# A change to a kernel

A Trainium2 kernel in Tile for eight cores. Each change is traced through the code before it is run; then its result is given, and at the end why.

## The inputs

From the reference program:

~~~python
kernel_name = 'mk_prb_d1_jaxref_r4_9e46e3'
_drawn_inputs = setup_float32
def setup_float32(seed: int=0):
    np.random.seed(seed)
    _w = jnp.asarray
    def _L0_attn_setup():
        import jax, jax.numpy as jnp
        import numpy as np
        B, T, D, H = (2, 512, 256, 16)
        key = jax.random.key(0)
        k0, k1, k2, k3 = jax.random.split(key, 4)
        s = 0.02
        return {'x': jax.random.normal(k0, (B, T, D), dtype=jnp.float32), 'Wqkv': jax.random.normal(k1, (3 * D, D), dtype=jnp.float32) * s, 'Wout': jax.random.normal(k2, (D, D), dtype=jnp.float32) * s, 'bout': jax.random.normal(k3, (D,), dtype=jnp.float32) * s}
    _L0_attn_in = _L0_attn_setup()
    def _L0_ffn_setup():
        import jax, jax.numpy as jnp
        import numpy as np
        BLOCK = 16
        _GRID = jnp.array([0.0, 0.5, 1.0, 1.5, 2.0, 3.0, 4.0, 6.0], dtype=jnp.float32)
        _MID = jnp.array([0.25, 0.75, 1.25, 1.75, 2.5, 3.5, 5.0], dtype=jnp.float32)
        def fp4_quant_dequant(x):
            shape = x.shape
            xb = x.reshape(shape[:-1] + (shape[-1] // BLOCK, BLOCK))
            scale = jnp.max(jnp.abs(xb), axis=-1, keepdims=True) / 6.0
            scale = jnp.maximum(scale, jnp.float32(1e-12))
            xn = xb / scale
            idx = jnp.searchsorted(_MID, jnp.abs(xn))
            q = _GRID[idx] * jnp.sign(xn) * scale
            return q.reshape(shape)
        def fp4_linear(x, w):
            xq = fp4_quant_dequant(x)
            wq = fp4_quant_dequant(w)
            return jnp.einsum('bsk,nk->bsn', xq, wq)
        key = jax.random.key(0)
        k1, k2, k3, k4 = jax.random.split(key, 4)
        H, I = (256, 704)
        x = jax.random.normal(k1, (4, 1024, H), dtype=jnp.float32)
        w_gate = jax.random.normal(k2, (I, H), dtype=jnp.float32) * 0.02
        w_up = jax.random.normal(k3, (I, H), dtype=jnp.float32) * 0.02
        w_down = jax.random.normal(k4, (H, I), dtype=jnp.float32) * 0.02
        return {'x': x, 'w_gate': w_gate, 'w_up': w_up, 'w_down': w_down}
    _L0_ffn_in = _L0_ffn_setup()
    _d = {'L0_attn_x': _L0_attn_in['x'], 'L0_attn_Wqkv': _L0_attn_in['Wqkv'], 'L0_attn_Wout': _L0_attn_in['Wout'], 'L0_attn_bout': _L0_attn_in['bout'], 'L0_ffn_w_gate': _L0_ffn_in['w_gate'], 'L0_ffn_w_up': _L0_ffn_in['w_up'], 'L0_ffn_w_down': _L0_ffn_in['w_down']}
    _x0 = _d['L0_attn_x']
    _d['L0_attn_x'] = jax.random.normal(jax.random.fold_in(jax.random.key(0), 1), (4, 2048, 256), dtype=_x0.dtype)
    del _x0
    return _d
def setup_float32(seed=0):
    import zlib
    import numpy as np
    out = dict(_drawn_inputs(seed))
    spreads = {}
    factors = {'L0_attn_Wqkv': 8.0,
     'L0_attn_Wout': 8.0,
     'L0_attn_bout': 62.08,
     'L0_ffn_w_gate': 8.0,
     'L0_ffn_w_up': 8.0,
     'L0_ffn_w_down': 8.0}
    for name, (base, spread) in spreads.items():
        noise = np.random.default_rng([zlib.crc32(name.encode()), seed]).standard_normal(out[name].shape)
        drawn = base * np.exp(spread * noise) if base else spread * noise
        out[name] = jnp.asarray(drawn.astype(out[name].dtype))
    for name, factor in factors.items():
        out[name] = (out[name] * factor).astype(out[name].dtype)
    return out
def setup_inputs():
    return {k: jnp.asarray(v).astype(jnp.bfloat16) for k, v in setup_float32(0).items()}
~~~

## The kernel

This version passes the check below.

~~~python
import concourse.bass as bass
import concourse.tile as tile
from concourse import mybir
F32 = mybir.dt.float32
BF16 = mybir.dt.bfloat16
F16 = mybir.dt.float16
I32 = mybir.dt.int32
ACT = mybir.ActivationFunctionType
ALU = mybir.AluOpType
AX = mybir.AxisListType
ENG = mybir.EngineType
BIG = -1.0e30
ONES = 65536.0
EPS = 2.0**-84
FLOOR = 2.0**-100
TWO22 = 2.0**22
SIXTH = (1.0 / 6.0) * (1.0 + 2.0**-20)
def input_shard_spec():
    eight = ("core_a", "core_b", "hbm")
    return {
        "L0_attn_x": (("core_a", "core_b"), None, None),
        "L0_ffn_w_gate": (eight, None),
        "L0_ffn_w_up": (eight, None),
        "L0_ffn_w_down": (eight, None),
    }
def _pieces(qlo, qhi, in_order):
    pcs = []
    for m in range(qhi // 64):
        qs = max(qlo, 64 * m)
        pcs.append((m, qs, qhi - qs, 64 * m >= qlo))
    units, rest = [], list(pcs)
    while rest:
        u = [rest.pop(0)]
        left = 512 - u[0][2]
        while True:
            fit = [p for p in rest if p[2] <= left]
            if not fit:
                break
            p = max(fit, key=lambda z: z[2])
            rest.remove(p)
            u.append(p)
            left -= p[2]
        units.append(u)
    if in_order:
        units.sort(key=lambda u: max(p[0] for p in u))
    return units
def kernel(tc, ins, outs):
    nc = tc.nc
    with (
        tc.sbuf_pool(name="const", bufs=1) as const,
        tc.sbuf_pool(name="work", bufs=2) as work,
        tc.sbuf_pool(name="ppool", bufs=6) as ppool,
        tc.tile_pool(name="dram", bufs=2, space=bass.MemoryType.DRAM) as dram,
        tc.tile_pool(name="ps_s", bufs=3, space=bass.MemoryType.PSUM) as ps_s,
        tc.tile_pool(name="ps_o", bufs=1, space=bass.MemoryType.PSUM) as ps_o,
        tc.tile_pool(name="ps_m", bufs=1, space=bass.MemoryType.PSUM) as ps_m,
    ):
        with tc.manual_schedule(engines={ENG.PE, ENG.Activation, ENG.DVE, ENG.Pool}):
            _body(tc, nc, ins, outs, const, work, ppool, dram, ps_s, ps_o, ps_m)
def _body(tc, nc, ins, outs, const, work, ppool, dram, ps_s, ps_o, ps_m):
    x = ins["L0_attn_x"]
    wqkv, wout, bout = ins["L0_attn_Wqkv"], ins["L0_attn_Wout"], ins["L0_attn_bout"]
    wg, wu, wd = ins["L0_ffn_w_gate"], ins["L0_ffn_w_up"], ins["L0_ffn_w_down"]
    out = outs[0]
    rsp = nc.sync.partition_id() % 2
    xv = x[0].rearrange("(t p w) d -> w p t d", p=128, w=2)
    xo = const.tile([128, 8, 256], BF16, name="xo")
    xt = work.tile([128, 8, 256], BF16, name="xt", tag="xt", bufs=1)
    own, oth = xv[bass.ds(rsp, 1)], xv[bass.ds(1 - rsp, 1)]
    wqn = work.tile([128, 6, 256], BF16, name="wqn", tag="h", bufs=4)
    won = const.tile([128, 2, 256], BF16, name="won")
    gun = const.tile([88, 2, 256], BF16, name="gun")
    wdn = work.tile([32, 704], BF16, name="wdn", tag="h", bufs=4)
    woT = [const.tile([128, 256], BF16, name=f"woT{c}") for c in range(4)]
    nc.sync.dma_start(out=xo[:, 4:8], in_=own[0][:, 4:8])
    nc.sync.dma_start(out=xo[:, 0:1], in_=own[0][:, 0:1])
    nc.sync.dma_start(out=xt[:, 0:1], in_=oth[0][:, 0:1])
    nc.scalar.dma_start(out=wqn[:], in_=wqkv.rearrange("(n p) k -> p n k", p=128))
    nc.sync.dma_start(out=xo[:, 1:4], in_=own[0][:, 1:4])
    nc.sync.dma_start(out=xt[:, 1:8], in_=oth[0][:, 1:8])
    nc.sync.dma_start(out=gun[:, 0], in_=wg[:, :])
    nc.sync.dma_start(out=gun[:, 1], in_=wu[:, :])
    nc.sync.dma_start(out=wdn[:], in_=wd[:, :])
    nc.sync.dma_start(out=won[:], in_=wout.rearrange("(n p) k -> p n k", p=128))
    io = const.tile([128, 128], I32, name="io")
    nc.gpsimd.iota(io[:], pattern=[[1, 128]], base=0, channel_multiplier=-1)
    iop = const.tile([128, 1], I32, name="iop")
    nc.gpsimd.iota(iop[:], pattern=[[0, 1]], base=0, channel_multiplier=1)
    iod = const.tile([128, 2, 64], I32, name="iod")
    nc.gpsimd.iota(iod[:], pattern=[[-32, 2], [1, 64]], base=0, channel_multiplier=0)
    zero = const.tile([128, 1], F32, name="zero")
    nc.vector.memset(zero[:], 0.0)
    warm = const.tile([128, 1], F32, name="warm")
    nc.scalar.activation(warm[:], zero[:], ACT.Exp)
    wqT = const.tile([128, 2, 16, 32], BF16, name="wqT")
    wkT = const.tile([128, 2, 16, 32], BF16, name="wkT")
    wvT = const.tile([128, 2, 256], BF16, name="wvT")
    nc.vector.memset(wqT[:], 0.0)
    nc.vector.memset(wkT[:], 0.0)
    neghalf = const.tile([128, 16], F32, name="neghalf")
    nc.vector.memset(neghalf[:], -0.5)
    iof = const.tile([128, 128], F32, name="iof")
    nc.vector.tensor_copy(iof[:], io[:])
    idb = const.tile([128, 128], BF16, name="idb")
    idh = const.tile([128, 128], F16, name="idh")
    nc.vector.tensor_scalar(out=idb[:], in0=iof[:], scalar1=0.0, scalar2=None, op0=ALU.is_equal)
    sel = const.tile([128, 32], BF16, name="sel")
    with nc.allow_low_precision("one-hot sums"):
        nc.vector.tensor_reduce(
            out=sel[:], in_=idb[:].rearrange("p (g j) -> p j g", g=4), axis=AX.X, op=ALU.add
        )
    rowm = const.tile([128, 1], F32, name="rowm")
    nc.vector.tensor_copy(rowm[:], sel[:, 16:17])
    CLS = ((0, 2, 0.0), (2, 8, 20.0), (8, 32, 35.0), (32, 512, 50.0))
    shiftpat = const.tile([128, 512], BF16, name="shiftpat")
    for a, b, c in CLS:
        nc.vector.tensor_scalar(
            out=shiftpat[:, a:b], in0=rowm[:].to_broadcast([128, b - a]), scalar1=-4.0 * c, scalar2=None, op0=ALU.mult
        )
    shift50 = const.tile([128, 1], F32, name="shift50")
    nc.vector.tensor_copy(shift50[:], shiftpat[:, 511:512])
    vA = const.tile([128, 16, 16, 32], BF16, name="vA")
    def masks():
        nc.vector.tensor_scalar(out=iop[:], in0=iop[:], scalar1=31, scalar2=None, op0=ALU.bitwise_and)
        pmod = const.tile([128, 1], F32, name="pmod")
        nc.vector.tensor_copy(pmod[:], iop[:])
        dif = const.tile([128, 2, 64], F32, name="dif")
        nc.vector.tensor_copy(dif[:], iod[:])
        nc.vector.tensor_scalar(out=dif[:], in0=dif[:], scalar1=pmod[:], scalar2=None, op0=ALU.subtract)
        mboth = const.tile([128, 2, 2, 64], BF16, name="mboth")
        for par in range(2):
            nc.vector.tensor_scalar(
                out=mboth[:, par], in0=dif[:], scalar1=float(par), scalar2=BIG, op0=ALU.is_ge, op1=ALU.mult
            )
        nc.vector.tensor_copy(maskk[:, :, 0, :], mboth[:, 1])
        rdv = nc.vector.partition_id() % 2
        nc.vector.tensor_copy(maskk[:, :, 1, :].unsqueeze(1), mboth[:, bass.ds(rdv, 1)])
        nc.vector.tensor_copy(idh[:], idb[:])
    maskk = const.tile([128, 2, 2, 64], BF16, name="maskk")
    mv = const.tile([128, 16, 2], F32, name="mv")
    rstd = const.tile([128, 16], F32, name="rstd")
    ve = const.tile([128, 16], F32, name="ve")
    def src(s):
        return xo[:, s] if s < 8 else xt[:, s - 8]
    nmean = const.tile([128, 16], F32, name="nmean")
    def ln_stats(slots):
        prev = None
        for s in list(slots) + [None]:
            if s is not None:
                st = work.tile([128, 6], F32, name="st", bufs=4)
                nc.vector.bn_stats(out=st[:], in_=src(s))
            if prev:
                nc.vector.bn_aggr(out=mv[:, prev[0]], in_=prev[1][:])
            prev = (s, st)
    def ln_rstd(a, b, step=1):
        sl = slice(a, b, step)
        nc.vector.tensor_scalar(out=ve[:, sl], in0=mv[:, sl, 1], scalar1=1e-5, scalar2=None, op0=ALU.add)
        nc.gpsimd.tensor_tensor(out=rstd[:, sl], in0=ve[:, sl], in1=neghalf[:, sl], op=ALU.pow)
    xnT = work.tile([128, 2, 16, 2, 64], BF16, name="xnT", tag="xnT", bufs=1)
    def ln_apply(s):
        xn = work.tile([128, 256], BF16, name="xn", bufs=4)
        nc.vector.tensor_scalar(
            out=xn[:], in0=src(s), scalar1=mv[:, s, 0:1], scalar2=rstd[:, s : s + 1], op0=ALU.subtract, op1=ALU.mult
        )
        return xn
    def half(dt=F32, shape=None):
        return ps_m.tile(shape or [128, 512], dt, name="m", tag="m")
    def big():
        return ps_s.tile([128, 2, 512], F32, name="s", tag="s")
    def evac(eng, dst, srcap):
        if eng is nc.scalar:
            nc.scalar.activation(dst, srcap, ACT.Identity)
        else:
            nc.vector.tensor_copy(dst, srcap)
    def ln_transpose(banks, slots, xns, eng):
        for i, (s, xn) in enumerate(zip(slots, xns)):
            pt = banks[i // 2].bitcast(BF16).rearrange("p (a k d) -> p a k d", a=4, k=2)[:, i % 2]
            for k in range(2):
                nc.tensor.transpose(pt[:, k], xn[:, k * 128 : (k + 1) * 128], idb[:])
        for i, s in enumerate(slots):
            pt = banks[i // 2].bitcast(BF16).rearrange("p (a k d) -> p a k d", a=4, k=2)[:, i % 2]
            t, par = s % 8, s // 8
            evac(eng, xnT[:, :, 2 * t : 2 * t + 2, par, :], pt.rearrange("p k (m i) -> p k m i", m=2))
    def w_attn(which, eng):
        dst = (wqT, wkT, wvT)[which]
        pt = half(BF16, [128, 2, 256])
        for k in range(2):
            for n in range(2):
                nc.tensor.transpose(
                    pt[:, k, n * 128 : (n + 1) * 128], wqn[:, 2 * which + n, k * 128 : (k + 1) * 128], idb[:]
                )
        if which < 2:
            for k in range(2):
                evac(eng, dst[:, k, :, 0:16], pt[:, k].rearrange("p (h d) -> p h d", h=16))
        else:
            evac(eng, dst[:], pt[:])
    qT = [const.tile([128, 1024], BF16, name=f"qT{c}") for c in range(4)]
    kT = [const.tile([128, 2048], BF16, name=f"kT{c}") for c in range(4)]
    def q_mm(pq, c, g):
        for k in range(2):
            nc.tensor.matmul(
                pq, lhsT=wqT[:, k, 4 * c : 4 * c + 4, :], rhs=xnT[:, k, 8 * g : 8 * g + 8, 0, :],
                start=(k == 0), stop=(k == 1),
            )
    def q_evac(pq, c, g):
        a = 512 * g
        if g:
            nc.vector.tensor_scalar(
                out=qT[c][:, a : a + 512], in0=pq, scalar1=shift50[:], scalar2=None, op0=ALU.add
            )
        else:
            nc.vector.tensor_tensor(out=qT[c][:, 0:512], in0=pq, in1=shiftpat[:], op=ALU.add)
    def k_mm(pk, c, m0, nb):
        for k in range(2):
            nc.tensor.matmul(
                pk, lhsT=wkT[:, k, 4 * c : 4 * c + 4, :], rhs=xnT[:, k, m0 : m0 + nb],
                start=(k == 0), stop=(k == 1),
            )
    def k_evac(pk, c, m0, nb):
        nc.vector.tensor_scalar(
            out=kT[c][:, m0 * 128 : (m0 + nb) * 128], in0=pk, scalar1=rowm[:], scalar2=None, op0=ALU.add
        )
    def k_proj(c, m0, nb):
        pk = half()
        k_mm(pk[:, : nb * 128], c, m0, nb)
        k_evac(pk[:, : nb * 128], c, m0, nb)
    def q_proj(c, g):
        pq = half()
        q_mm(pq[:], c, g)
        q_evac(pq[:], c, g)
    def v_proj(m, n=2, pv=None):
        pv = half()[:] if pv is None else pv
        pv = pv.rearrange("p (m d) -> p m d", m=2)
        for j in range(n):
            for k in range(2):
                nc.tensor.matmul(pv[:, j], lhsT=xnT[:, k, m + j], rhs=wvT[:, k], start=(k == 0), stop=(k == 1))
        nc.vector.tensor_copy(vA[:, m : m + n, :, 0:16], pv[:, :n].rearrange("p m (h d) -> p m h d", h=16))
    oT = [const.tile([128, 1024], BF16, name=f"oT{c}") for c in range(4)]
    def score_offs(unit):
        offs, off = [], 0
        for p in unit:
            offs.append(off)
            off += p[2]
        return offs, off
    def scores(c, unit, offs, ss, heads):
        for (m, q0, w, masked), off in zip(unit, offs):
            for g in heads:
                r = slice(32 * g, 32 * g + 32)
                nc.tensor.matmul(
                    ss[g // 2][:, g % 2, off : off + w], lhsT=kT[c][r, m * 128 : (m + 1) * 128],
                    rhs=qT[c][r, q0 : q0 + w], start=True, stop=not masked, tile_position=(32 * g, 0),
                )
            if masked:
                for hf in range(2):
                    for g in heads:
                        r = slice(32 * g, 32 * g + 32)
                        nc.tensor.matmul(
                            ss[g // 2][:, g % 2, off + 32 * hf : off + 32 * hf + 32], lhsT=maskk[r, hf],
                            rhs=sel[r, :], start=False, stop=(hf == 1), tile_position=(32 * g, 0),
                        )
    def exps(s, tot):
        p = ppool.tile([128, 2, 512], BF16, name="p", tag="p")
        nc.scalar.activation(p[:, :, :tot], s[:, :, :tot], ACT.Exp, scale=0.25)
        return p
    def av(o, c, unit, ps, offs, g0, last):
        for (m, q0, w, masked), off in zip(unit, offs):
            for g in range(4):
                nc.tensor.matmul(
                    o[32 * g : 32 * g + 32, q0 - g0 : q0 - g0 + w], lhsT=vA[:, m, 4 * c + g, :],
                    rhs=ps[g // 2][:, g % 2, off : off + w], start=(m == 0), stop=last and m == unit[-1][0], tile_position=(0, 32 * g),
                )
    two = {}
    def norm_dma(o, c, g0, w, sums):
        n = w // 32
        if w == 512:
            ob = work.tile([128, 512], F32, name="ob", bufs=2)
            rb = work.tile([128, 512], F32, name="rb", bufs=2)
        else:
            if not two:
                two["ob"] = work.tile([128, 4, 256], F32, name="ob2", tag="xt", bufs=1)
                two["rb"] = work.tile([128, 4, 256], F32, name="rb2", tag="xnT", bufs=1)
            ob, rb = two["ob"][:, c], two["rb"][:, c]
        nc.vector.tensor_copy(ob[:, :w], o[:, :w])
        t = ck.dv(0.1 + w * 0.00105)
        lc = work.tile([128, 16], F32, name="lc", bufs=5)
        for g in range(4):
            nc.sync.dma_start(out=lc[32 * g : 32 * g + 32, :n], in_=ob[32 * g + 16 : 32 * g + 17, :w])
        rd = dram.tile([4, 512], F32, name="rd", bufs=5)
        yield t + 4.0, "v"
        rc = work.tile([128, 16], F32, name="rc", bufs=5)
        nc.vector.tensor_scalar(out=rc[:, :n], in0=lc[:, :n], scalar1=FLOOR, scalar2=None, op0=ALU.max)
        nc.vector.reciprocal(rc[:, :n], rc[:, :n])
        t = ck.dv(0.17)
        for g in range(4):
            nc.sync.dma_start(out=rd[g : g + 1, :w], in_=rc[32 * g : 32 * g + 32, :n])
        for g in range(4):
            nc.sync.dma_start(out=rb[32 * g : 32 * g + 32, :w], in_=rd[g : g + 1, :w].to_broadcast([32, w]))
        yield t + 7.0, "v"
        divide(oT[c][:, g0 : g0 + w], ob[:, :w], rb[:, :w], sums)
        ck.dv(0.1 + w * 0.00105)
    acc = const.tile([128, 16], F32, name="acc")
    def divide(dst, num, rec, sums):
        if sums is None:
            nc.vector.tensor_tensor(out=dst, in0=num, in1=rec, op=ALU.mult)
        else:
            nc.vector.scalar_tensor_tensor(
                out=dst, in0=num, scalar=EPS, in1=rec, op0=ALU.add, op1=ALU.mult, accum_out=sums
            )
    def norm_now(o, c, g0, w, sums=None):
        oc = work.tile([128, 128], F32, name="oc", bufs=2)
        nc.vector.tensor_copy(oc[:, :w], o[:, :w])
        rh = work.tile([128, 128], F32, name="rh", bufs=2)
        nc.vector.stream_shuffle(rh[:, :w], oc[:, :w], [16] * 32)
        nc.vector.tensor_scalar(out=rh[:, :w], in0=rh[:, :w], scalar1=FLOOR, scalar2=None, op0=ALU.max)
        nc.vector.reciprocal(rh[:, :w], rh[:, :w])
        divide(oT[c][:, g0 : g0 + w], oc[:, :w], rh[:, :w], sums)
    wsh = const.tile([128, 544], BF16, name="wsh")
    wall = const.tile([128, 8, 544], BF16, name="wall")
    resid = const.tile([128, 8, 256], F32, name="resid")
    xqT = const.tile([128, 2, 1024], F16, name="xqT")
    def quantise(dst, srcap, nblk, np_=128):
        n = nblk * 16
        while flight[0] >= 2:
            yield ck.now + 0.5, "v"
        flight[0] += 1
        am = work.tile([128, 64], F32, name="am", bufs=3)
        sb = srcap.rearrange("p (n e) -> p n e", e=16)
        nc.vector.tensor_reduce(out=am[:np_, :nblk], in_=sb, axis=AX.X, op=ALU.max, apply_absolute_value=True)
        sc = work.tile([128, 2, 64], F32, name="sc", bufs=4)
        nc.vector.tensor_scalar(
            out=sc[:np_, 1, :nblk], in0=am[:np_, :nblk], scalar1=SIXTH, scalar2=1e-12, op0=ALU.mult, op1=ALU.max
        )
        nc.vector.reciprocal(sc[:np_, 0, :nblk], sc[:np_, 1, :nblk])
        bc = [sc[:np_, i, :nblk].unsqueeze(2).to_broadcast([np_, nblk, 16]) for i in range(2)]
        v = work.tile([128, 704], F32, name="qv", bufs=3)
        c = work.tile([128, 704], F32, name="qc", bufs=2)
        vv, cc = v[:np_, :n], c[:np_, :n]
        vb = vv.rearrange("p (n e) -> p n e", e=16)
        td = ck.dv(0.3 + n * 0.00105 + nblk * 0.0061)
        nc.gpsimd.tensor_tensor(out=vb, in0=sb, in1=bc[0], op=ALU.mult)
        yield ck.po(n * 0.0021, td) + 0.1, "v"
        nc.vector.tensor_scalar(
            out=cc.bitcast(I32), in0=vv.bitcast(I32), scalar1=0x7FF00000, scalar2=None, op0=ALU.bitwise_and
        )
        nc.vector.tensor_scalar(out=cc, in0=cc, scalar1=1.5, scalar2=TWO22, op0=ALU.max, op1=ALU.mult)
        td = ck.dv(0.13 + n * 0.00105)
        nc.gpsimd.tensor_tensor(out=vv, in0=vv, in1=cc, op=ALU.add)
        nc.gpsimd.tensor_tensor(out=vv, in0=vv, in1=cc, op=ALU.subtract)
        nc.gpsimd.tensor_tensor(out=dst.rearrange("p (n e) -> p n e", e=16), in0=vb, in1=bc[1], op=ALU.mult)
        flight[0] -= 1
        yield ck.po(n * 0.0063, td) + 0.1, "m"
    def w_chain():
        yield 0, "v"
        nc.vector.memset(wsh[:], 0.0)
        ck.dv(0.2)
        gq = work.tile([88, 2, 256], F16, name="gq", tag="h", bufs=4)
        yield from quantise(gq[:].rearrange("p n k -> p (n k)"), gun[:].rearrange("p n k -> p (n k)"), 32, 88)
        pt = half(F16, [128, 4, 88])
        for k in range(2):
            for j in range(2):
                nc.tensor.transpose(pt[:, 2 * k + j], gq[:, j, k * 128 : (k + 1) * 128], idh[:88, :88])
        nc.vector.tensor_copy(wsh[:, 0:352].bitcast(F16), pt[:].rearrange("p n k -> p (n k)"))
        ck.dv(0.3)
        yield 0, "v"
        dq = const.tile([32, 704], BF16, name="dq")
        yield from quantise(dq[:], wdn[:], 44, 32)
        pt = half(BF16, [128, 6, 32])
        for j in range(6):
            kk = min(128, 704 - 128 * j)
            nc.tensor.transpose(pt[:kk, j], dq[:, 128 * j : 128 * j + kk], idb[:32, :32])
        nc.vector.tensor_copy(wsh[:, 352:512], pt[:, 0:5].rearrange("p j n -> p (j n)"))
        nc.vector.tensor_copy(wsh[0:64, 512:544], pt[0:64, 5])
        t = ck.dv(0.4)
        cc.remote_dma_broadcast_einops(wall[:], wsh[:], remote_sem=cc.sems[0], repeat="R p f -> S p R f")
        cc.wait_inc(cc.sems[0], 16, acquire=[wall[:]])
        yield t + 6.0, "v"
    def w_o_chain():
        yield 0, "v"
        wop = work.tile([128, 2, 16, 32], BF16, name="wop", tag="h", bufs=4)
        nc.gpsimd.memset(wop[:], 0.0)
        nc.gpsimd.tensor_scalar(
            out=wop[:, 0, :, 0:16], in0=won[:, 0].rearrange("p (h d) -> p h d", h=16), scalar1=ONES, scalar2=None,
            op0=ALU.mult,
        )
        nc.gpsimd.tensor_scalar(
            out=wop[:, 1, :, 0:16], in0=won[:, 1].rearrange("p (h d) -> p h d", h=16), scalar1=ONES, scalar2=None,
            op0=ALU.mult,
        )
        yield ck.po(2.0, ck.now), "m"
        for c in (0, 2):
            pt = half(BF16, [128, 2, 2, 128])
            for i in range(2):
                for u in range(2):
                    nc.tensor.transpose(
                        pt[:, i, u], wop[:, u, 4 * (c + i) : 4 * (c + i) + 4, :].rearrange("p h d -> p (h d)"), idb[:]
                    )
            for i in range(2):
                nc.vector.tensor_copy(woT[c + i][:], pt[:, i].rearrange("p u k -> p (u k)"))
            ck.dv(0.4)
            yield 0, "m"
        nc.sync.dma_start(out=woT[0][16:17, :], in_=bout[:].unsqueeze(0))
    def x_chain(t):
        yield 0, "v"
        xq = work.tile([128, 2, 256], F16, name="xq", bufs=2)
        xf = work.tile([128, 2, 256], F32, name="xf", bufs=2)
        for j in range(2):
            nc.vector.tensor_scalar(
                out=xf[:, j], in0=xo[:, t + j], scalar1=mv[:, t + j, 0:1], scalar2=rstd[:, t + j : t + j + 1],
                op0=ALU.subtract, op1=ALU.mult,
            )
        ck.dv(0.5)
        yield from quantise(xq[:].rearrange("p t d -> p (t d)"), xf[:].rearrange("p t d -> p (t d)"), 32)
        pt = half(F16, [128, 2, 2, 128])
        for j in range(2):
            for k in range(2):
                nc.tensor.transpose(pt[:, k, j], xq[:, j, k * 128 : (k + 1) * 128], idh[:])
        nc.vector.tensor_copy(xqT[:, :, t * 128 : (t + 2) * 128], pt[:].rearrange("p k j i -> p k (j i)"))
        ck.dv(0.4)
        xdone.update((t, t + 1))
    gview = [[wall[:, :, 176 * k + 88 * w : 176 * k + 88 * w + 88].bitcast(F16) for w in range(2)] for k in range(2)]
    def ffn_chain(t):
        h = work.tile([128, 704], F32, name="h", tag="h", bufs=4)
        for i in range(2):
            yield 0, "big"
            gu = big()
            def mm(w):
                for k in range(2):
                    nc.tensor.matmul(
                        gu[:, w, :352].rearrange("p (r n) -> p r n", r=4), lhsT=xqT[:, k, t * 128 : (t + 1) * 128],
                        rhs=gview[k][w][:, 4 * i : 4 * i + 4], start=(k == 0), stop=(k == 1),
                    )
                ck.pe(0.6)
            mm(0)
            th = work.tile([128, 352], F32, name="th", bufs=2)
            late.append(lambda gu=gu, th=th: nc.scalar.activation(th[:], gu[:, 0, :352], ACT.Tanh, scale=0.5))
            yield ck.now + 0.8, "v"
            mm(1)
            a = h[:, 352 * i : 352 * i + 352]
            nc.vector.scalar_tensor_tensor(
                out=a, in0=th[:], scalar=1.0, in1=gu[:, 0, :352], op0=ALU.add, op1=ALU.mult
            )
            nc.vector.scalar_tensor_tensor(
                out=a, in0=a, scalar=0.5, in1=gu[:, 1, :352], op0=ALU.mult, op1=ALU.mult
            )
            ck.dv(1.0)
        yield 0, "v"
        hq = work.tile([128, 704], BF16, name="hq", bufs=2)
        yield from quantise(hq[:], h[:], 44)
        hT = work.tile([128, 6, 128], BF16, name="hT", bufs=2)
        pt = half(BF16, [128, 6, 128])
        for j in range(6):
            kk = min(128, 704 - 128 * j)
            nc.tensor.transpose(pt[:kk, j], hq[:, 128 * j : 128 * j + kk], idb[:])
        nc.vector.tensor_copy(hT[:, 0:5], pt[:, 0:5])
        nc.vector.tensor_copy(hT[0:64, 5], pt[0:64, 5])
        td = ck.dv(0.6)
        ck.pe(0.65)
        yield td + 0.1, "m"
        py = half(F32, [128, 256])
        for j in range(6):
            kk = min(128, 704 - 128 * j)
            nc.tensor.matmul(
                py[:], lhsT=hT[:kk, j], rhs=wall[:kk, :, 352 + 32 * j : 384 + 32 * j], start=(j == 0), stop=(j == 5)
            )
        nc.vector.tensor_tensor(out=resid[:, t], in0=py[:], in1=xo[:, t], op=ALU.add)
        ck.dv(0.35)
        ck.pe(1.3)
        fdone.add(t)
    mine = const.tile([128, 8, 256], BF16, name="mine")
    SENDS = ((4, 8), (2, 4), (1, 2), (0, 1))
    every = [const.tile([128, 8, b - a, 256], BF16, name=f"every{i}") for i, (a, b) in enumerate(SENDS[:3])]
    mlast = const.tile([128, 258], BF16, name="mlast")
    elast = const.tile([128, 8, 258], BF16, name="elast")
    bad = const.tile([128, 4], F32, name="bad")
    ov = out.rearrange("b (t p w) d -> w p b t d", p=128, w=2)
    def out_proj(t):
        py = half(F32, [128, 256])
        for c in range(4):
            nc.tensor.matmul(
                py[:], lhsT=oT[c][:, t * 128 : (t + 1) * 128], rhs=woT[c][:], start=(c == 0), stop=(c == 3)
            )
        nc.vector.tensor_tensor(out=mine[:, t] if t else mlast[:, 0:256], in0=py[:], in1=resid[:, t], op=ALU.add)
        ck.dv(0.35)
        ck.pe(0.85)
    def flag(i):
        n = 128 * (SENDS[i][1] - SENDS[i][0])
        ok = work.tile([128, 4], F32, name="ok", bufs=2)
        nc.vector.tensor_scalar(
            out=ok[:], in0=acc[:, 4 * i : 4 * i + 4], scalar1=n * (1.0 + 2.0**-16), scalar2=None, op0=ALU.is_le
        )
        low = work.tile([128, 1], F32, name="low", bufs=2)
        nc.vector.tensor_reduce(out=low[:], in_=ok[:], axis=AX.X, op=ALU.min)
        nc.vector.tensor_scalar(
            out=bad[:, i : i + 1], in0=low[:], scalar1=0.5, scalar2=rowm[:], op0=ALU.is_lt, op1=ALU.mult
        )
    def send(cc, i, sem):
        a, b = SENDS[i]
        if i == 3:
            cc.remote_dma_broadcast_einops(elast[:], mlast[:], remote_sem=sem, repeat="R p f -> S p R f")
        else:
            cc.remote_dma_broadcast_einops(
                every[i][:], mine[:, a:b], remote_sem=sem, repeat="R p t d -> S p R t d"
            )
    def store(cc, i, sem):
        a, b = SENDS[i]
        got = elast if i == 3 else every[i]
        cc.wait_inc(sem, 16, acquire=[got[:]])
        for r in range(2):
            for t in range(b - a):
                g = got[:, :, 0:256] if i == 3 else got[:, :, t]
                (nc.scalar if r and i >= 2 else nc.sync).dma_start(
                    out=ov[r][:, :, a + t], in_=g.rearrange("p (b r) d -> p r b d", r=2)[:, r]
                )
    def slow_path():
        notrow = work.tile([128, 1], F32, name="notrow")
        nc.vector.tensor_scalar(out=notrow[:], in0=rowm[:], scalar1=-1.0, scalar2=1.0, op0=ALU.mult, op1=ALU.add)
        for c in range(4):
            nc.vector.tensor_scalar(out=qT[c][:], in0=qT[c][:], scalar1=notrow[:], scalar2=None, op0=ALU.mult)
        df = iof[:].rearrange("p (b j) -> p b j", b=2)
        fm = work.tile([128, 2, 2, 64], F32, name="fm", tag="qv", bufs=3)
        nc.vector.tensor_scalar(out=fm[:, :, 0], in0=df, scalar1=0.0, scalar2=BIG, op0=ALU.is_gt, op1=ALU.mult)
        fo = work.tile([128, 2, 2, 64], F32, name="fo", tag="qv", bufs=3)
        for r in range(2):
            nc.vector.tensor_scalar(
                out=fo[:, r], in0=df, scalar1=float(r), scalar2=BIG, op0=ALU.is_ge, op1=ALU.mult
            )
        rdv = nc.vector.partition_id() % 2
        nc.vector.tensor_copy(fm[:, :, 1].unsqueeze(1), fo[:, bass.ds(rdv, 1)])
        neg = work.tile([128, 16, 32], BF16, name="neg", tag="qc", bufs=2)
        nc.vector.memset(neg[:], 0.0)
        for t in range(8):
            mx = work.tile([128, 16, 4], F32, name="mx", tag="am", bufs=3)
            nch = (t + 2) // 2
            for c in range(4):
                for pr in range(2):
                    for j in range(nch):
                        w = min(512, 256 * (t + 1) - 512 * j)
                        sp = big()
                        for i in range(2):
                            g = 2 * pr + i
                            r = slice(32 * g, 32 * g + 32)
                            nc.tensor.matmul(
                                sp[:, i, :w], lhsT=qT[c][r, 128 * t : 128 * t + 128],
                                rhs=kT[c][r, 512 * j : 512 * j + w], start=True, stop=True, tile_position=(32 * g, 0),
                            )
                        if j == nch - 1:
                            for i in range(2):
                                nc.vector.tensor_tensor(
                                    out=sp[:, i, w - 256 : w], in0=sp[:, i, w - 256 : w],
                                    in1=fm[:].rearrange("p b r j -> p (b r j)"), op=ALU.add,
                                )
                        h = 4 * c + 2 * pr
                        nc.vector.tensor_reduce(out=mx[:, h : h + 2, j], in_=sp[:, :, :w], axis=AX.X, op=ALU.max)
            m1 = work.tile([128, 16], F32, name="m1")
            nc.vector.tensor_reduce(out=m1[:], in_=mx[:, :, :nch], axis=AX.X, op=ALU.max)
            nc.vector.tensor_scalar(out=neg[:, :, 16], in0=m1[:], scalar1=-1.0, scalar2=None, op0=ALU.mult)
            for c in range(4):
                pt = half(BF16, [128, 128])
                nc.tensor.transpose(pt[:], neg[:, 4 * c : 4 * c + 4, :].rearrange("p g j -> p (g j)"), idb[:])
                q = qT[c][:, 128 * t : 128 * t + 128]
                nc.vector.tensor_tensor(out=q, in0=q, in1=pt[:], op=ALU.add)
        for ta, tb in SENDS:
            for c in range(4):
                o = ps_o.tile([128, 512], F32, name="o", tag="o")
                units = _pieces(128 * ta, 128 * tb, False)
                for ui, unit in enumerate(units):
                    offs, tot = score_offs(unit)
                    ss = [big(), big()]
                    scores(c, unit, offs, ss, (0, 1, 2, 3))
                    ps = [exps(p, tot) for p in ss]
                    av(o, c, unit, ps, offs, 128 * ta, ui == len(units) - 1)
                for a in range(ta, tb):
                    norm_now(o[:, 128 * (a - ta) : 128 * (a - ta) + 128], c, 128 * a, 128)
        for t in range(8):
            out_proj(t)
        with tc.collective(
            replica_groups=[list(range(8))], shared_outs=[elast[:]] + [e[:] for e in every], sems=len(SENDS)
        ) as c2:
            for i in range(len(SENDS)):
                send(c2, i, c2.sems[i])
                store(c2, i, c2.sems[i])
    class Clock:
        now = dve = pool = 0.0
        credit = 1.0
        used = 0.0
        def pe(self, cost):
            self.credit -= cost
            self.used += cost
        def dv(self, cost):
            self.dve = max(self.dve, self.now) + cost
            return self.dve
        def po(self, cost, after):
            self.pool = max(self.pool, after + 0.15) + cost
            return self.pool
    ck = Clock()
    TRACE = False
    xdone, fdone, late, flight = set(), set(), [], [0]
    class Bg:
        def __init__(self):
            self.procs, self.mused = [], 0
        def add(self, name, gen, front=False):
            e = [name, gen, 0, "v"]
            self.procs.insert(0 if front else len(self.procs), e)
            self.step(e)
        def step(self, e):
            try:
                e[2], e[3] = next(e[1])
            except StopIteration:
                self.procs.remove(e)
        def run(self, ms, slack, bigs=0):
            did = False
            ms = ms - self.mused if ms else 0
            while ck.dve <= ck.now + slack:
                for e in self.procs:
                    if e[2] <= ck.now + 0.3 and (ck.credit > 0 or e[3] == "v") and (e[3] == "v" or e[3] == "m" and ms or e[3] == "big" and bigs):
                        break
                else:
                    break
                if e[3] == "m":
                    ms -= 1
                    self.mused += 1
                if e[3] == "big":
                    bigs -= 1
                    did = True
                self.step(e)
            return did
        def need(self, *names):
            for e in list(self.procs):
                while e in self.procs and e[0] in names:
                    self.step(e)
    bg = Bg()
    cc_cm = tc.collective(
        replica_groups=[list(range(8))], shared_outs=[wall[:], elast[:]] + [e[:] for e in every], sems=1 + len(SENDS)
    )
    cc = cc_cm.__enter__()
    def warm_pe(n):
        wb = half()
        for _ in range(n):
            nc.tensor.matmul(
                wb[:], lhsT=wqT[:, 0, 0:4, :], rhs=wkT[:, 0].rearrange("p a b -> p (a b)"), start=True, stop=True
            )
    warm_pe(6)
    for which in (0, 1):
        w_attn(which, nc.scalar)
    warm_pe(6)
    ln_stats((4, 5, 6, 7))
    ln_rstd(4, 8)
    ln_stats((0, 8))
    ln_rstd(0, 9, 8)
    ln_stats((1, 9))
    hb = [big(), big()]
    for i, s in enumerate((4, 5, 6, 7)):
        ln_transpose([hb[i // 2][:, i % 2]], (s,), [ln_apply(s)], nc.scalar)
    hb = half()
    ln_transpose([hb[:]], (0, 8), [ln_apply(0), ln_apply(8)], nc.vector)
    nc.gpsimd.memset(vA[:, 0:2, :, 16:32], ONES)
    ln_stats((2, 10))
    ln_rstd(1, 3)
    ln_rstd(9, 11)
    nc.gpsimd.memset(vA[:, 2:16, :, 16:32], ONES)
    hb = big()
    k_mm(hb[:, 1, :256], 0, 0, 2)
    q_mm(hb[:, 0], 0, 1)
    k_evac(hb[:, 1, :256], 0, 0, 2)
    q_evac(hb[:, 0], 0, 1)
    kv_head = []
    PAIRS = {1: (1, 9, 2, 10), 3: (3, 11, 12), 5: (13, 14), 7: (15,)}
    xns = {}
    def kv_stats(t):
        ln_stats(PAIRS[t])
        if t == 3:
            ln_rstd(3, 4)
            ln_rstd(11, 13)
        else:
            ln_rstd(PAIRS[t][0], PAIRS[t][-1] + 1)
        ck.dv(0.45 * len(PAIRS[t]))
    def kv_apply(t):
        xns[t] = [ln_apply(s) for s in PAIRS[t]]
        ck.dv(0.27 * len(PAIRS[t]))
    def kv_t(t):
        hb = big()
        ln_transpose([hb[:, 0], hb[:, 1]], PAIRS[t], xns[t], nc.vector)
        ck.dv(0.2 * len(PAIRS[t]))
        ck.pe(0.2 * len(PAIRS[t]))
    def kv_k(t):
        n = min(2, 8 - t)
        k_proj(0, 2 * t, 2 * n)
        ck.dv(0.35 * n)
        ck.pe(0.45 * n)
    def kv_v(t):
        n = min(2, 8 - t)
        pb = big()
        for i in range(2 * n):
            for k in range(2):
                nc.tensor.matmul(
                    pb[:, i // 2, 256 * (i % 2) : 256 * (i % 2) + 256], lhsT=xnT[:, k, 2 * t + i], rhs=wvT[:, k],
                    start=(k == 0), stop=(k == 1),
                )
        nc.vector.tensor_copy(
            vA[:, 2 * t : 2 * t + 2 * n, :, 0:16], pb[:, :n].rearrange("p b (m h d) -> p (b m) h d", m=2, h=16)
        )
        ck.dv(0.6 * n)
        ck.pe(0.9 * n)
    def v_first():
        w_attn(2, nc.vector)
        v_proj(0)
        ck.dv(1.2)
    kv_apply(1)
    BEFORE = {
        0: [(kv_t, 1)], 1: [(kv_k, 1)], 2: [(kv_v, 1)], 3: [(kv_t, 3)], 4: [(kv_k, 3)], 5: [(kv_v, 3)],
        6: [(kv_t, 5)], 7: [(kv_k, 5)], 8: [(kv_v, 5)], 9: [(kv_t, 7)], 10: [(kv_k, 7)], 11: [(kv_v, 7)],
    }
    AFTER = {0: [(kv_stats, 3)], 2: [(kv_apply, 3)], 4: [(kv_stats, 5)], 5: [(kv_apply, 5)], 7: [(kv_stats, 7)], 8: [(kv_apply, 7)]}
    def kq(c):
        for m0 in range(0, 16, 4):
            yield 0, "m"
            k_proj(c, m0, 4)
            ck.dv(0.7)
            ck.pe(0.9)
        for g in (1, 0):
            yield 0, "m"
            q_proj(c, g)
            ck.dv(0.7)
            ck.pe(0.9)
    def q00():
        yield 0, "m"
        q_proj(0, 0)
        ck.dv(0.7)
        ck.pe(0.9)
    def x_all(tiles):
        for t in tiles:
            yield from x_chain(t)
    def ffn_all(tiles):
        for t in tiles:
            while t not in xdone or any(e[0] == "w" for e in bg.procs):
                yield ck.now + 1, "v"
            yield from ffn_chain(t)
    bg.add("w", w_chain())
    bg.add("x", x_all((4, 6, 0, 2)))
    for i, t in enumerate((4, 5, 6, 7)):
        bg.add(f"f{i}", ffn_all((t, t - 4)))
    bg.add("wo", w_o_chain())
    bg.add("q0", q00())
    for c in (1, 2, 3):
        bg.add(f"kq{c}", kq(c))
    work_list = []
    for gi, (ta, tb) in enumerate(SENDS):
        for c in range(4):
            units = _pieces(128 * ta, 128 * tb, gi == 0 and c == 0)
            for ui, unit in enumerate(units):
                work_list.append((gi, c, ui, unit, ui == len(units) - 1))
    def finish(i):
        yield 0, "v"
        a, b = SENDS[i]
        while any(e[0] == f"n{i}" for e in bg.procs) or not all(t in fdone for t in range(a, b)):
            yield ck.now + 0.5, "v"
        for t in range(a, b):
            yield 0, "m"
            out_proj(t)
        flag(i)
        send(cc, i, cc.sems[1 + i])
        yield ck.now + WAITS[i], "v"
        if i < 2:
            store(cc, i, cc.sems[1 + i])
    WAITS = (20.0, 12.0, 0.0)
    def after_av(gi, c, o, last):
        if not last:
            return
        a, b = SENDS[gi]
        sums = acc[:, 4 * gi + c : 4 * gi + c + 1]
        if gi < 2:
            bg.add(f"n{gi}", norm_dma(o, c, 128 * a, 128 * (b - a), sums), True)
        else:
            norm_now(o, c, 128 * a, 128 * (b - a), sums)
            ck.dv(1.3)
        if c == 3 and gi < 3:
            bg.add("fin", finish(gi), True)
    prev = None
    o = None
    borrowed = False
    for gi, c, ui, unit, last in work_list:
        if ui == 0:
            if gi == 0 and c:
                bg.need(f"kq{c}")
            if gi == 1 and c == 0:
                bg.need("q0")
        if gi == 0 and c == 0 and ui:
            pass
        offs, tot = score_offs(unit)
        bg.mused = 0
        ss = [big(), big()]
        for _ in range(int((1000 - ck.used / 0.00083) / 450) if gi < 2 else 0):
            nc.tensor.matmul(ss[0][:, 0], lhsT=idb[:], rhs=qT[0][:, 512:1024], start=True, stop=True)
        ck.used = 0.0
        if borrowed:
            scores(c, unit, offs, ss, (0, 1))
            if prev:
                av(*prev[0])
                after_av(*prev[1])
                prev = None
            scores(c, unit, offs, ss, (2, 3))
        else:
            scores(c, unit, offs, ss, (0, 1, 2, 3))
        first = gi == 0 and c == 0
        if first and ui in BEFORE:
            borrowed = False
            for f, t in BEFORE[ui]:
                f(t)
                borrowed = f is not kv_k
            if ui == 0:
                v_first()
        else:
            borrowed = bg.run(0, 2.5, 1)
        pa = exps(ss[0], tot)
        for f in late:
            f()
            ck.now += 0.35
        late.clear()
        pb = exps(ss[1], tot)
        ck.now += tot * 4 * 0.000833 + 0.1
        ck.credit = min(2.0, ck.credit + 1.8)
        if TRACE:
            print(f"{ck.now:7.1f} dve {ck.dve - ck.now:5.1f} pool {ck.pool - ck.now:5.1f} credit {ck.credit:5.1f}", gi, c, ui, [(e[0], round(e[2] - ck.now, 1), e[3]) for e in bg.procs], sorted(fdone))
        if first:
            for f, t in AFTER.get(ui, ()):
                f(t)
            if ui == 5:
                masks()
                ck.dv(1.0)
            if ui >= 6:
                bg.run(0, 0.5)
            if 6 <= ui <= 11:
                bg.step(next(e for e in bg.procs if e[0] == "kq1"))
                bg.mused = 1
        else:
            e = next((e for e in bg.procs if e[0] == f"kq{c + 1}"), None)
            if gi == 0 and ui in (1, 3, 5, 7, 9, 10) and e:
                bg.step(e)
                bg.mused = 1
            bg.run(1, 2.0)
        if prev:
            av(*prev[0])
            after_av(*prev[1])
        if ui == 0:
            o = ps_o.tile([128, 512], F32, name="o", tag="o")
        prev = ((o, c, unit, (pa, pb), offs, 128 * SENDS[gi][0], last), (gi, c, o, last))
        if not first or ui >= 5:
            bg.run(1, 1.0 if first else 2.0)
    av(*prev[0])
    after_av(*prev[1])
    for _ in range(500):
        if not bg.procs:
            break
        ck.now += 1.0
        ck.credit = 100.0
        for f in late:
            f()
        late.clear()
        bg.run(9, 100, 9)
    flag(3)
    nc.vector.memset(mlast[:, 257:258], 0.0)
    nc.vector.tensor_reduce(out=mlast[:, 256:257], in_=bad[:], axis=AX.X, op=ALU.max)
    out_proj(0)
    send(cc, 3, cc.sems[4])
    store(cc, 2, cc.sems[3])
    store(cc, 3, cc.sems[4])
    cc_cm.__exit__(None, None, None)
    anyf = const.tile([128, 1], BF16, name="anyf")
    nc.vector.tensor_reduce(out=anyf[:], in_=elast[:, :, 256], axis=AX.X, op=ALU.max)
    pf = half(F32, [1, 1])
    nc.tensor.matmul(pf[:], lhsT=anyf[:], rhs=anyf[:], start=True, stop=True)
    flagi = const.tile([1, 1], I32, name="flagi")
    nc.vector.tensor_copy(flagi[:], pf[:])
    redo = nc.values_load(flagi[0:1, 0:1], min_val=0, max_val=128)
    with tc.If(redo > 0):
        slow_path()
~~~

## The check

Each version is built for the chip and then run in the instruction-level simulator with its race detector on. The run must end, and the outputs must be finite and agree with the reference within bounds. A version can fail by a data race, a semaphore race, a deadlock, NaN or inf, wrong values, a read of memory that it has not written, or a refusal by the build. The simulator fills memory that was never written with NaN and refuses most reads of bytes that still belong to an earlier tile. Tile gives a tile its slot at its first write; tiles of one tag take their slots in the order in which the code first writes them, while other ready work may be reordered; a deadlock over slots is found when the kernel is built. The race detector takes semaphore waits and drains, with what follows from them, as order. Queue order serves between TensorE's matmuls and transposes, except in the row-tile case below; on another engine it does not order a compute instruction's write after an earlier compute instruction's read, whatever the distance. It also counts as data races, when nothing orders them, two engines on one PSUM bank and 32-partition quadrant, reads included; two matmuls from different row tiles of one tiling mode into one bank and quadrant; and two Pool instructions in which different Q7 cores both read or both write the same 16 partitions, the cores being counted from each operand's start partition. A wait on an engine's compute instruction covers its earlier compute instructions. Most reads of SBUF or PSUM bytes last written under another tensor's name are refused, padding included.

## Change 1, to the kernel above

~~~diff
--- before.py
+++ after.py
@@ -11,7 +11,8 @@
 ENG = mybir.EngineType
 BIG = -1.0e30
 ONES = 65536.0
-EPS = 2.0**-84
+LOWEST = 2.0**-70
+HIGHEST = 3.0e38
 FLOOR = 2.0**-100
 TWO22 = 2.0**22
 SIXTH = (1.0 / 6.0) * (1.0 + 2.0**-20)
@@ -269,51 +270,24 @@
                     o[32 * g : 32 * g + 32, q0 - g0 : q0 - g0 + w], lhsT=vA[:, m, 4 * c + g, :],
                     rhs=ps[g // 2][:, g % 2, off : off + w], start=(m == 0), stop=last and m == unit[-1][0], tile_position=(0, 32 * g),
                 )
-    two = {}
-    def norm_dma(o, c, g0, w, sums):
+    rsum = const.tile([128, 4, 4, 16], F32, name="rsum")
+    def norm(o, c, g0, w, sm=None):
         n = w // 32
-        if w == 512:
-            ob = work.tile([128, 512], F32, name="ob", bufs=2)
-            rb = work.tile([128, 512], F32, name="rb", bufs=2)
-        else:
-            if not two:
-                two["ob"] = work.tile([128, 4, 256], F32, name="ob2", tag="xt", bufs=1)
-                two["rb"] = work.tile([128, 4, 256], F32, name="rb2", tag="xnT", bufs=1)
-            ob, rb = two["ob"][:, c], two["rb"][:, c]
-        nc.vector.tensor_copy(ob[:, :w], o[:, :w])
-        t = ck.dv(0.1 + w * 0.00105)
-        lc = work.tile([128, 16], F32, name="lc", bufs=5)
-        for g in range(4):
-            nc.sync.dma_start(out=lc[32 * g : 32 * g + 32, :n], in_=ob[32 * g + 16 : 32 * g + 17, :w])
-        rd = dram.tile([4, 512], F32, name="rd", bufs=5)
-        yield t + 4.0, "v"
-        rc = work.tile([128, 16], F32, name="rc", bufs=5)
-        nc.vector.tensor_scalar(out=rc[:, :n], in0=lc[:, :n], scalar1=FLOOR, scalar2=None, op0=ALU.max)
-        nc.vector.reciprocal(rc[:, :n], rc[:, :n])
-        t = ck.dv(0.17)
-        for g in range(4):
-            nc.sync.dma_start(out=rd[g : g + 1, :w], in_=rc[32 * g : 32 * g + 32, :n])
-        for g in range(4):
-            nc.sync.dma_start(out=rb[32 * g : 32 * g + 32, :w], in_=rd[g : g + 1, :w].to_broadcast([32, w]))
-        yield t + 7.0, "v"
-        divide(oT[c][:, g0 : g0 + w], ob[:, :w], rb[:, :w], sums)
-        ck.dv(0.1 + w * 0.00105)
-    acc = const.tile([128, 16], F32, name="acc")
-    def divide(dst, num, rec, sums):
-        if sums is None:
-            nc.vector.tensor_tensor(out=dst, in0=num, in1=rec, op=ALU.mult)
-        else:
-            nc.vector.scalar_tensor_tensor(
-                out=dst, in0=num, scalar=EPS, in1=rec, op0=ALU.add, op1=ALU.mult, accum_out=sums
-            )
-    def norm_now(o, c, g0, w, sums=None):
-        oc = work.tile([128, 128], F32, name="oc", bufs=2)
-        nc.vector.tensor_copy(oc[:, :w], o[:, :w])
-        rh = work.tile([128, 128], F32, name="rh", bufs=2)
-        nc.vector.stream_shuffle(rh[:, :w], oc[:, :w], [16] * 32)
-        nc.vector.tensor_scalar(out=rh[:, :w], in0=rh[:, :w], scalar1=FLOOR, scalar2=None, op0=ALU.max)
-        nc.vector.reciprocal(rh[:, :w], rh[:, :w])
-        divide(oT[c][:, g0 : g0 + w], oc[:, :w], rh[:, :w], sums)
+        ot = work.tile([128, 512], F32, name="ot", bufs=2)
+        nc.vector.transpose(ot[:, :w], o[:, :w])
+        ob = ot[:, :w].rearrange("p (n d) -> p n d", d=32)
+        if sm is None:
+            sm = work.tile([128, 16], F32, name="sm")[:]
+        nc.vector.tensor_scalar(out=sm[:, :n], in0=ob[:, :, 16], scalar1=FLOOR, scalar2=None, op0=ALU.max)
+        rc = work.tile([128, 16], F32, name="rc", bufs=2)
+        nc.vector.reciprocal(rc[:, :n], sm[:, :n])
+        on = work.tile([128, 512], BF16, name="on", bufs=2)
+        nc.vector.tensor_tensor(
+            out=on[:, :w].rearrange("p (n d) -> p n d", d=32), in0=ob,
+            in1=rc[:, :n].unsqueeze(2).to_broadcast([128, n, 32]), op=ALU.mult,
+        )
+        nc.vector.transpose(oT[c][:, g0 : g0 + w], on[:, :w])
+        ck.dv(0.5 + 0.0033 * w)
     wsh = const.tile([128, 544], BF16, name="wsh")
     wall = const.tile([128, 8, 544], BF16, name="wall")
     resid = const.tile([128, 8, 256], F32, name="resid")
@@ -483,15 +457,14 @@
         ck.dv(0.35)
         ck.pe(0.85)
     def flag(i):
-        n = 128 * (SENDS[i][1] - SENDS[i][0])
-        ok = work.tile([128, 4], F32, name="ok", bufs=2)
-        nc.vector.tensor_scalar(
-            out=ok[:], in0=acc[:, 4 * i : 4 * i + 4], scalar1=n * (1.0 + 2.0**-16), scalar2=None, op0=ALU.is_le
-        )
+        n = 4 * (SENDS[i][1] - SENDS[i][0])
+        ends = work.tile([128, 2], F32, name="ends", bufs=2)
+        nc.vector.tensor_reduce(out=ends[:, 0:1], in_=rsum[:, i, :, :n], axis=AX.XY, op=ALU.min)
+        nc.vector.tensor_reduce(out=ends[:, 1:2], in_=rsum[:, i, :, :n], axis=AX.XY, op=ALU.max)
         low = work.tile([128, 1], F32, name="low", bufs=2)
-        nc.vector.tensor_reduce(out=low[:], in_=ok[:], axis=AX.X, op=ALU.min)
-        nc.vector.tensor_scalar(
-            out=bad[:, i : i + 1], in0=low[:], scalar1=0.5, scalar2=rowm[:], op0=ALU.is_lt, op1=ALU.mult
+        nc.vector.tensor_scalar(out=low[:], in0=ends[:, 0:1], scalar1=LOWEST, scalar2=None, op0=ALU.is_lt)
+        nc.vector.scalar_tensor_tensor(
+            out=bad[:, i : i + 1], in0=ends[:, 1:2], scalar=HIGHEST, in1=low[:], op0=ALU.is_gt, op1=ALU.max
         )
     def send(cc, i, sem):
         a, b = SENDS[i]
@@ -569,8 +542,7 @@
                     scores(c, unit, offs, ss, (0, 1, 2, 3))
                     ps = [exps(p, tot) for p in ss]
                     av(o, c, unit, ps, offs, 128 * ta, ui == len(units) - 1)
-                for a in range(ta, tb):
-                    norm_now(o[:, 128 * (a - ta) : 128 * (a - ta) + 128], c, 128 * a, 128)
+                norm(o, c, 128 * ta, 128 * (tb - ta))
         for t in range(8):
             out_proj(t)
         with tc.collective(
@@ -752,7 +724,7 @@
     def finish(i):
         yield 0, "v"
         a, b = SENDS[i]
-        while any(e[0] == f"n{i}" for e in bg.procs) or not all(t in fdone for t in range(a, b)):
+        while not all(t in fdone for t in range(a, b)):
             yield ck.now + 0.5, "v"
         for t in range(a, b):
             yield 0, "m"
@@ -767,12 +739,7 @@
         if not last:
             return
         a, b = SENDS[gi]
-        sums = acc[:, 4 * gi + c : 4 * gi + c + 1]
-        if gi < 2:
-            bg.add(f"n{gi}", norm_dma(o, c, 128 * a, 128 * (b - a), sums), True)
-        else:
-            norm_now(o, c, 128 * a, 128 * (b - a), sums)
-            ck.dv(1.3)
+        norm(o, c, 128 * a, 128 * (b - a), rsum[:, gi, c])
         if c == 3 and gi < 3:
             bg.add("fin", finish(gi), True)
     prev = None
@@ -788,11 +755,19 @@
             pass
         offs, tot = score_offs(unit)
         bg.mused = 0
-        ss = [big(), big()]
-        for _ in range(int((1000 - ck.used / 0.00083) / 450) if gi < 2 else 0):
+        small = tot <= 256
+        if small:
+            s4 = big()[:].rearrange("p b (i q) -> p (b i) q", q=256)
+            ss = [s4[:, 0:2], s4[:, 2:4]]
+        else:
+            ss = [big(), big()]
+        for _ in range(int((1000 - ck.used / 0.00083) / 450) if gi < 2 and not small else 0):
             nc.tensor.matmul(ss[0][:, 0], lhsT=idb[:], rhs=qT[0][:, 512:1024], start=True, stop=True)
         ck.used = 0.0
-        if borrowed:
+        if small:
+            scores(c, unit, offs, ss, (0, 2))
+            scores(c, unit, offs, ss, (1, 3))
+        elif borrowed:
             scores(c, unit, offs, ss, (0, 1))
             if prev:
                 av(*prev[0])
@@ -811,12 +786,18 @@
                 v_first()
         else:
             borrowed = bg.run(0, 2.5, 1)
-        pa = exps(ss[0], tot)
+        if small:
+            p4 = ppool.tile([128, 4, 256], BF16, name="p", tag="p")
+            nc.scalar.activation(p4[:, :, :tot], s4[:, :, :tot], ACT.Exp, scale=0.25)
+            pa, pb = p4[:, 0:2], p4[:, 2:4]
+        else:
+            pa = exps(ss[0], tot)
         for f in late:
             f()
             ck.now += 0.35
         late.clear()
-        pb = exps(ss[1], tot)
+        if not small:
+            pb = exps(ss[1], tot)
         ck.now += tot * 4 * 0.000833 + 0.1
         ck.credit = min(2.0, ck.credit + 1.8)
         if TRACE:
~~~

### Trace

**Step 1. Hunks, in order.**
- Constants: `EPS` goes; `LOWEST` and `HIGHEST` arrive.
- `norm_dma`, `divide`, `norm_now`, `two` and `acc` go. `norm` arrives, with `rsum` [128,4,4,16] and work tags `ot`, `sm`, `rc`, `on`. It reads PSUM `o` and writes `oT[c]`.
- `flag` reads `rsum` instead of `acc`; tag `ends` replaces `ok`.
- `slow_path` calls `norm` once per group and head block.
- `finish` drops its test for `n{i}` processes.
- `after_av` calls `norm` inline.
- Main loop: units with `tot <= 256` take one `big()` (two banks) for four heads, in two `scores` calls with one exp into `p4`, tag `p`.

**Step 2. `EPS` and the removed names.** Is any old use left? `EPS` stood only in `divide`, and `acc` only in `divide`, `flag` and `after_av`, all rewritten. `two`, with its reuse of tags `xt` and `xnT`, is gone. Closed by the deletions themselves.

**Step 3. `norm`, layout.** `nc.vector.transpose(ot[:, :w], o[:, :w])` works in 32×32 blocks, as the Trainium skill's VectorE page states. Block (g, n) of `o` has d on partitions and q on columns. Afterwards partition 32g+j, column 32n+d holds value d of query 32n+j. So `ob[:, :, 16]` is the sum column, since `vA[..., 16:32]` is `ONES`. For w=512, n=16, which fits `sm` and `rc`; for w=128, n=4. The second transpose takes bf16 `on` to bf16 `oT`, which restores the layout. Row 16 becomes sum/sum, about 1, which is what `woT[0][16:17]` (the bias row) needs. The instruction has one PSUM input and an SBUF output. Layout holds.

**Step 4. `norm`, bytes written before read.** Does `o` have all its columns? For gi=0, m=0 has q0=512 and w=512 with `start=(m == 0)`, covering columns 0–511. For gi=3, m=0 gives w=128 and `norm` reads w=128. `rsum[:, gi, c]` receives columns 0 to n-1, and `flag(i)` reads `:n` with n = 4·(tiles): 16, 8, 4, 4, equal to w/32 each time. All four c are written before `finish(gi)` is added at c == 3, and before the final `flag(3)`. `norm` now runs inline, so dropping the `n{i}` test loses no ordering: `out_proj` is traced after the `oT` writes.

**Step 5. `flag`, values.** `ends` gets a min and a max over [128,4,n], two free axes. `low` is 0 or 1, and `bad` is max(gt, low), fully written per column. Could a normal sum fall below 2^-70? A 50 shift gives e^-50, about 2^-72; `ONES` brings 2^16, so about 2^-56 times the exp sum. That has room, and a false flag would only run `slow_path`. Not a fault on these lines.

**Step 6. Which units are small.** `_pieces(512, 1024)`: nine units of 512, then {m9 448, m15 64}, {m10 384, m14 128}, {m11 320, m13 192}, and {m12 256}, tot=256: small. With `in_order` (c=0), m12 sorts to ui=9; for c=1..3 it is last, ui=12. `_pieces(256, 512)`: {m0,m1}, {m2,m3}, {m4,m5,m7}, {m6}, tot=128: small. `_pieces(128, 256)`: one unit, 128+128+128+64=448: not small. `_pieces(0, 128)`: {m0 128, m1 64}, tot=192: small. So the branch does run, first at gi=0, c=0, ui=9.

**Step 7. Small branch, banks.** `big()` is [128,2,512] fp32, each 512 columns one 2 KiB bank. `rearrange("p b (i q) -> p (b i) q", q=256)` gives index 0 = bank 0 columns 0–255, 1 = bank 0 columns 256–511, 2 and 3 = the halves of bank 1. `ss = [s4[:, 0:2], s4[:, 2:4]]`, and `scores` writes `ss[g // 2][:, g % 2, ...]`. Heads 0 and 1 therefore share bank 0, and heads 2 and 3 share bank 1. In the earlier layout each of the four heads had its own bank.

**Step 8. Do the `start` flags clear a live group?** At ui=9, `scores(..., (0, 2))` issues h0 and h2 with `start=True`, then their masks with hf=0 and hf=1 (m12 is masked, 768 >= 512). Only then does `(1, 3)` start and clear the banks' bits. Head 0's group has ended by then and data is not cleared. In gi=3 each piece's start and masks finish before the next piece's start on that bank. In issue order the bits are sound.

**Step 9. Are h0 and h1 ordered in bank 0?** Each matmul has `tile_position=(32 * g, 0)` with K=32 operands `kT[c][r, ...]` and 128 output partitions, so all four quadrants are written. Issue sequence at ui=9:
- h0 matmul, row tile 0, bank 0; h2 matmul, row tile 64, bank 1;
- masks: h0, h2, h0, h2;
- h1 matmul, row tile 32, bank 0.

Between h0's last mask matmul and h1's first matmul stands only h2's mask in bank 1, itself a row-tiled matmul. No other engine's instruction, mode change or wait lies between the two `scores` calls. The slot wait falls on the first write to the tile, before h0. The columns are disjoint, and both instructions sit on TensorE, so the only order is the queue's. The Trainium skill's PSUM page says different row tiles may not access one bank at once, that software must synchronise them, and that such writes raise a collision. The check likewise excepts row tiles from queue order and counts this pair as a race. Splitting the calls into (0,2) and (1,3) separates the pair in issue only. h3 (row tile 96) after h2 (row tile 64) in bank 1 is the same pair again. The suspicion stands.

**Step 10. Does scheduling avoid it?** PE is in `manual_schedule`, so the issue order is as printed, and every small unit repeats the pattern: four in gi=0, four in gi=1, four in gi=3. The larger units keep one bank per head.

**Step 11. Remaining places.** `p4` [128,4,256] bf16 is 2048 bytes per partition, the same as `p`. Its slices feed `av` as `ps[g // 2][:, g % 2, ...]`, which matches. The exp reads `:tot` of each of four rows, all written. `pb` is set in both branches. In a small unit `prev` is consumed after the exps, as in the unborrowed path. SBUF use falls with `ob`, `rb`, `oc`, `rh` and `lc` gone.

**Step 12. Weighing.** `norm` and `flag` trace clean. The one fault is two row tiles of one tiling mode writing one PSUM bank and quadrant with nothing between them. It is present on every schedule, first at gi=0, c=0, ui=9. Values would probably be right in a simulator that executes in order, so the race detector is expected to speak first: a data race.

Verdict before the run: it fails with a data race (chance of passing: 7 in 100).

### Result

The version failed with a data race.

~~~text
concourse.bass_interp.WorkerRaceCondition: Worker process crashed during simulation: 1 (exit code 1), 2 (exit code 1), 3 (exit code 1), 4 (exit code 1), 5 (exit code 1), 6 (exit code 1), 7 (exit code 1), 8 (exit code 1)
Worker 1 raised bass_rust.PsumBankConflict: PSUM bank conflict (core 0): PE WRITE(s_612) and the earlier PE WRITE(s_612) both use PSUM bank 4, partitions 0-31, and nothing orders them: the earlier instruction is PE instruction #362 and engine PE is only synchronized with PE instructions through #320. PSUM collision: two Tensor Engine matmuls from different row tiles (stationary operands at SBUF partitions 0 and 32, tiling mode 32x128) write the same PSUM bank quadrant (partitions 0-127 and 0-127) without ordering. The PE array runs different row tiles of one tiling mode concurrently; on trn2 t [cut]
Prior Instruction I-617 :  PE Matmult out=[dt.float32@s_612_set+32:[[1024, 128], [1, 32]]] in=[dt.bfloat16@sel_160_set:[[32, 32], [1, 32]], dt.bfloat16@maskk_172_set+128:[[256, 32], [1, 128]]] start_tensor_calc=False stop_tensor_calc=True tile_size=(32, 128) tile_position=(0, 0) ldweights=False  layer=timed_kernel
Current Instruction I-619 :  PE Matmult out=[dt.float32@s_612_set+256:[[1024, 128], [1, 256]]] in=[dt.bfloat16@qT0_178_set+33536:[[1024, 32], [1, 256]], dt.bfloat16@kT0_182_set+67072:[[2048, 32], [1, 128]]] start_tensor_calc=True stop_tensor_calc=False tile_size=(32, 128) tile_position=(32, 0) ldweights=False  layer=timed_kernel
Prior Instruction Traceback:
File "kernel.py", line 60, in kernel
_body(tc, nc, ins, outs, const, work, ppool, dram, ps_s, ps_o, ps_m)
File "kernel.py", line 768, in _body
scores(c, unit, offs, ss, (0, 2))
File "kernel.py", line 258, in scores
nc.tensor.matmul(
Fil
~~~

## Trying a fix

Step 9 found this fault. Instructions I-617 (`maskk` and `sel`, head 0, stationary operand at partition 0) and I-619 (`kT0`, head 1, partition 32) both write `s_612`, PSUM bank 4. PE is synchronized only through #320, and I-617 is #362. The repair tried here puts a real wait between the two `scores` calls.

~~~diff
--- before.py
+++ after.py
@@ -767,4 +767,6 @@
         if small:
             scores(c, unit, offs, ss, (0, 2))
+            k = offs[-1] + 32
+            nc.vector.tensor_copy(s4[:, 1:4:2, 0:1], s4[:, 0:4:2, k : k + 1])
             scores(c, unit, offs, ss, (1, 3))
         elif borrowed:
~~~

The copy reads columns that the last masks of heads 0 and 2 write, so VectorE waits for them. It writes column 0 of heads 1 and 3, which their first matmuls overwrite with `start=True`, so TensorE waits for the copy in both banks. No tile is added, and program order admits no slot cycle. The main risks are a detector that does not carry order through VectorE, and a later fault in `norm` or `flag` that the crash hid. Chance of passing: 82 in 100.

The patched version passed the check.

The pass confirms that one VectorE copy between the two `scores` calls orders both pairs of heads, and that the shared exp into `p4` gives agreeing values; the patched version was not run on a chip. It cures the fault: the copy needs heads 0 and 2, and heads 1 and 3 need the copy. It gives up overlap between those two groups, and VectorE waits there. The printed code shows no other place to mend.

## Why change 1 failed

The deciding rule stands in the message and in the Trainium skill's PSUM page: different row tiles of one tiling mode may not write one bank and quadrant unordered. Before the change each of the four heads had its own bank. The hazard is real on a chip, though this spaced pair was not run there: that page reports error 1004 for such writes of four or more fp32 columns, and these are 32 and 256 wide.

The trace in hindsight. Step 9 decided it, and steps 6 and 7 gave the right unit and banks. Recounted, m12 is ui=9 for c=0 and ui=12 otherwise, and there are four small units in each of gi=0, 1 and 3.

Step 2 is false in "`acc` only in `divide`, `flag` and `after_av`": `divide` takes `sums` and never names `acc`, which stood in its allocation, `flag` and `after_av`. The conclusion there is unhurt.

The patched version keeps `norm` and `flag` and takes the `p4` path, so the pass agrees with steps 3 to 5 and step 11. It does not show what sums `flag` saw or whether `slow_path` ran, so step 5's room above 2^-70 rests on its own arithmetic. Step 12's "Values would probably be right" speaks of the order without a wait, and stays a guess, not run.

To carry over. When a change packs the outputs of several row-tiled matmuls into fewer PSUM banks, list the bank and row tile of each matmul and look for a wait between different row tiles of one tiling mode in one bank and quadrant; disjoint columns and an interposed matmul for another bank do not order them.
